# A change to a kernel

A Trainium2 kernel in raw Bass. Each change is traced through the code before it is run; then its result is given, and at the end why.

## The inputs

From the reference program:

~~~python
kernel_name = 'mk_decoder_preln_d2_seqx_r8_e7a213'
~~~

The reference program's inputs, by name, type and shape:

~~~text
x: float32 [2, 512, 128]
ctx_1024: float32 [2, 77, 128]
mask_BxSxS2_bk1: bool [2, 512, 77]
mask_Bx1x1xS2_if1: int32 [2, 1, 1, 77]
L0_attn_W_in: float32 [384, 128]
L0_attn_W_out: float32 [128, 128]
L0_attn_W_g1: float32 [128, 128]
L0_attn_W_g2: float32 [128, 128]
L0_attn_ln_w: float32 [128]
L0_xattn_Wq: float32 [128, 128]
L0_xattn_bq: float32 [128]
L0_xattn_Wk: float32 [128, 128]
L0_xattn_bk: float32 [128]
L0_xattn_Wv: float32 [128, 128]
L0_xattn_bv: float32 [128]
L0_xattn_Wo: float32 [128, 128]
L0_xattn_bo: float32 [128]
L0_ffn_Wr: float32 [128, 8]
L0_ffn_br: float32 [8]
L0_ffn_W1: float32 [8, 128, 256]
L0_ffn_W3: float32 [8, 128, 256]
L0_ffn_W2: float32 [8, 256, 128]
L1_attn_Wq: float32 [128, 128]
L1_attn_bq: float32 [128]
L1_attn_Wk: float32 [128, 128]
L1_attn_bk: float32 [128]
L1_attn_Wv: float32 [128, 128]
L1_attn_bv: float32 [128]
L1_xattn_Wq: float32 [128, 128]
L1_xattn_bq: float32 [128]
L1_xattn_Wk: float32 [128, 128]
L1_xattn_bk: float32 [128]
L1_xattn_Wv: float32 [128, 128]
L1_xattn_bv: float32 [128]
L1_xattn_Wo: float32 [128, 128]
L1_xattn_bo: float32 [128]
L1_ffn_Wr: float32 [128, 8]
L1_ffn_W1: float32 [8, 128, 512]
L1_ffn_b1: float32 [8, 512]
L1_ffn_W2: float32 [8, 512, 128]
L1_ffn_b2: float32 [8, 128]
~~~

## The kernel

This version passes the check below. Parts that the changes do not touch are left out, as marked.

~~~python
from collections import namedtuple
from contextlib import ExitStack
import numpy as np
import concourse.bass as bass
from concourse import mybir
ALU = mybir.AluOpType
ACT = mybir.ActivationFunctionType
AX = mybir.AxisListType
F32 = mybir.dt.float32
F32R = mybir.dt.float32r
BF16 = mybir.dt.bfloat16
U32 = mybir.dt.uint32
I32 = mybir.dt.int32
U8 = mybir.dt.uint8
B, S, D = 2, 512, 128
P = 128
TPB = S // P
NT = B * TPB
KEYS, H, HD = 77, 16, 8
HK = H * KEYS
NCH = -(-HK // P)
LASTR = HK - (NCH - 1) * P
NHC = 3
# ... lines 24 to 28 left out
LEVELS = 8
# ... lines 30 to 32 left out
HEAD_BASE = (0, 5, 10)
# ... lines 34 to 40 stand in the diff
LN_X, LN_GLA, LN_X0, LN_F0, LN_ATT, LN_X1, LN_F1 = range(7)
LN_AT = {kb: n for n, kb in enumerate([
# ... lines 43 to 46 left out
UNITS = [(b, e) for b in range(B) for e in range(E0)]
LEVEL_BANK = ((5, 6), (7, 4))
VREP_BANK = (3, 1)
A_TILES = ((0,), (1, 3), (2,))
A_COLS = (S, S, 2 * P)
A_PLACE = {0: (0, 0), 1: (1, 0), 3: (1, 3 * P), 2: (2, 0)}
A_BANK = ((5, 5, 5, 5, 5, 5, 5), (5, 3, 4, 5, 6, 3, 5))
def columns(*parts):
    at, out = 0, {}
# ... lines 56 to 59 left out
EARLY, EARLY_N = columns(("win", 3 * D), ("wg1", D), ("wg2", D), ("wout", D), ("lnw", 1), ("ident", P))
GLA_MASK_N = LEVELS * P
WORK, WORK_N = columns(
# ... lines 63 to 67 left out
    ("bo0", D), ("bo1", D), ("abv", D), ("br0", E0), ("b2", E1 * D),
# ... lines 69 to 75 stand in the diff
            return ctx.enter_context(nc.sbuf_tensor(name, shape, dt))
# ... lines 77 to 88 left out
        def wk(name, lo=0, n=None):
            at, size = WORK[name]
            return work_sb[:, at + lo:at + (size if n is None else lo + n)]
        def ea(name, lo=0, n=None):
            at, size = EARLY[name]
            return early_sb[:, at + lo:at + (size if n is None else lo + n)]
        def hf(name, rows=P):
            at, size = HALF[name]
            return half_sb[0:rows, at:at + size].bitcast(BF16)
        def arena(name, cols):
            offset = -(-nc.sbuf_base // 32) * 32
# ... lines 100 to 116 left out
        keyrows_sb = sb("keyrows_sb", [P, B, NCH], I32)
# ... lines 118 to 124 stand in the diff
        rowmax = sb("rowmax", [P, H])
# ... lines 126 to 132 left out
        two = sb("two", [P, 3, NT])
# ... lines 134 to 151 left out
        region_d, offset_d = arena("region_d", nx + nh + 2 * B * D)
        xd = region_d[:, 0:nx].rearrange("p (e b c) -> p e b c", e=E1, b=B)
# ... lines 154 to 164 stand in the diff
        names = """early_in glam_in work_in half_in masks_in ffn0_in ffn1_in out_done
        x_in0 x_in1 stats moments logvar rstd normed turned nT
# ... lines 167 to 174 stand in the diff
        a_q a_k a_qk a_v av_ready a_score a_raw a_pmax a_max a_gmax a_nmax a_exp a_sum a_gsum a_rtot a_pv x_att
# ... lines 176 to 180 left out
        seq = lambda t, b: t[:, b * S:(b + 1) * S]
        ident = ea("ident")
        def total(level, b):
            if level == 0:
                return seq(decay, b)
# ... lines 186 to 193 stand in the diff
            sp.dma_start(early_sb[:, :], early).then_inc(s.early_in, 16)
            sp.dma_start(X[:, TPB:NT, :], x[1].rearrange("(j p) d -> p j d", p=P)).then_inc(s.x_in1, 16)
            sp.dma_start(glam[:, 0:GLA_MASK_N], glamask).then_inc(s.glam_in, 16)
            sp.dma_start(work_sb[:, :], work).then_inc(s.work_in, 16)
            sp.wait_ge(s.work_in, 16)
# ... lines 199 to 223 stand in the diff
                             X[:, b * TPB:(b + 1) * TPB, :]).then_inc(s.out_done, 16)
            sp.wait_ge(s.out_done, 16 * B)
        @block.gpsimd
        def _(pool):
            pool.dma_start(half_sb[:, :], half).then_inc(s.half_in, 16)
# ... lines 229 to 234 stand in the diff
                    if lv == 1:
                        pool.wait_ge(s.f_ready, b + 1)
                        pool.wait_ge(s.k_ready, b + 1)
                    else:
                        pool.wait_ge(s.tot_step, B * (lv - 2) + b + 1)
                    t = total(lv - 1, b).rearrange("p (n two) -> p n two", two=2)
                    pool.tensor_tensor(total(lv, b), t[:, :, 0], t[:, :, 1], ALU.mult).then_inc(s.tot_step, 1)
                    pool.wait_ge(s.level_mm, B * lv + b + 1)
                    seg = 1 << (lv - 1)
# ... lines 244 to 260 stand in the diff
                        pool.tensor_tensor(
                            kblk[0:rows, l, b, g * GH * PK:(g + 1) * GH * PK].rearrange("p (h k) -> p h k", h=GH),
                            kstack[0:rows, g, at:at + PK].rearrange("p (one k) -> p one k", one=1).broadcast_to([rows, GH, PK]),
                            wk("stackmask")[0:rows, :].rearrange("p (h one) -> p h one", one=1).broadcast_to([rows, GH, PK]), ALU.mult)
                    pool.tensor_copy(kblk[0:last_rows, l, b, full * GH * PK:],
                                     kstack[0:last_rows, full, at:at + PK]).then_inc(s.kblk_ready, 1)
            def add_bias(l, b):
                pool.wait_ge(s.normed, LN_AT[LN_X1 if l else LN_X0, b] + 1)
                xs = X[:, b * TPB:(b + 1) * TPB, :]
                bo = wk("bo1" if l else "bo0").rearrange("p (one d) -> p one d", one=1).broadcast_to([P, TPB, D])
                pool.tensor_tensor(xs, xs, bo, ALU.add).then_inc(s.x_bias, 1)
            def attention(b):
                pool.wait_ge(s.a_max, b + 1)
# ... lines 274 to 283 stand in the diff
                pool.wait_ge(s.disp, j + 1)
                if j == 0:
                    pool.wait_ge(s.pT, 3 * 2 * NT)
                pool.tensor_tensor(
                    wdisp[:, j, :, :], disp[:, j, :, :],
                    coef[:, j, :].rearrange("p (e one) -> p e one", one=1).broadcast_to([P, E1, CAP]),
                    ALU.mult).then_inc(s.wdisp, 1)
        @block.scalar
        def _(act):
            def ln_rstd(k, b):
# ... lines 294 to 297 left out
                act.activation(logvar[:, :], moments[:, :, 1], ACT.Ln, bias=tiny[:, 0:1]).then_inc(s.logvar, 1)
# ... lines 299 to 303 left out
            act.wait_ge(s.setup, 1)
# ... lines 305 to 308 left out
            for b in range(B):
# ... lines 310 to 315 left out
                act.copy(seq(g1T, b), bank[2][:, :]).then_inc(s.g1_ready, 1)
                act.wait_ge(s.p_v, b + 1)
                act.copy(seq(v, b), bank[3][:, :]).then_inc(s.v_ready, 1)
                act.wait_ge(s.p_gate, b + 1)
                act.activation(seq(gate, b), bank[4][:, :], ACT.Sigmoid).then_inc(s.gate_ready, 1)
# ... lines 321 to 328 stand in the diff
                act.copy(seq(khat, b)[:, 0:3 * P], bank[2 * b][:, 0:3 * P]).then_inc(s.khat_ready, 1)
            for b in range(B):
                ln_rstd(LN_GLA, b)
                ln_out(LN_GLA, b, scale=ea("lnw"))
# ... lines 333 to 340 stand in the diff
                    act.activation(seq(aqT, b), bank[A_BANK[b][0]][:, :], ACT.Identity, bias=wk("abq")).then_inc(s.a_q, 1)
                elif part == 1:
                    act.wait_ge(s.a_qk, 2 * b + 2)
                    act.activation(seq(akT, b), bank[A_BANK[b][1]][:, :], ACT.Identity, bias=wk("abk")).then_inc(s.a_k, 1)
                elif part < 5:
                    k = part - 2
                    act.wait_ge(s.a_score, 3 * b + k + 1)
                    act.copy(expo[:, b, k, 0:A_COLS[k]], bank[A_BANK[b][3 + k]][:, 0:A_COLS[k]]).then_inc(s.a_raw, 1)
# ... lines 349 to 359 left out
            def cross(l):
                for i in range(NT + 2):
                    if l == 0:
# ... lines 363 to 369 stand in the diff
                        if i == 1:
# ... lines 371 to 376 stand in the diff
                        if k == 2 and i >= 2:
                            g = l * NT + i - 2
                            act.wait_ge(s.hT, g + 1)
                            act.activation(headsT[:, :], bank[7][:, 0:P], ACT.Identity, bias=wk(f"bv{l}")).then_inc(s.hT_ready, 1)
                        if 1 <= i <= NT:
                            g = l * NT + i - 1
                            if g and k == 0:
                                act.wait_ge(s.pv, g)
                            act.wait_ge(s.pT, 3 * g + k + 1)
                            pt = bank[3 + (3 * g + k) % 2]
                            if k < 2:
                                act.copy(ptT[:, 4 * k:4 * k + 4, :].rearrange("p c q -> p (c q)"), pt[:, :]).then_inc(s.pT_ready, 1)
# ... lines 389 to 394 stand in the diff
                        act.activation(probs[:, g % 2, :], probs[:, g % 2, :], ACT.Exp, scale=XSCALE).then_inc(s.exp_ready, 1)
# ... lines 396 to 401 stand in the diff
                        if i == 5:
                            ln_rstd(LN_F1, 0)
                        if i == 0:
                            ln_out(LN_ATT, 1)
                            for part in range(5):
# ... lines 407 to 409 left out
                        if i == 3:
                            query(1, 1)
                        if i == 8:
                            router_exp(0)
# ... lines 414 to 419 stand in the diff
            ln_rstd(LN_F0, 1)
            for i in range(len(UNITS)):
# ... lines 422 to 453 left out
                    attention(0, 5)
# ... lines 455 to 460 stand in the diff
            def dispatched(b):
                for hf_ in range(2):
                    act.wait_ge(s.xd, 2 * b + hf_ + 1)
                    act.copy(xd[:, 4 * hf_:4 * hf_ + 4, b, :],
# ... lines 465 to 470 left out
            for n in range(E1 * B):
                e, b = n // B, n % B
                act.wait_ge(s.dpT, n + 1)
                act.copy(dpT[:, b, e, :], bank[b][0:CAP, :]).then_inc(s.dpT_ready, 1)
        @block.vector
        def _(dve):
# ... lines 477 to 509 left out
            for lv in range(LEVELS):
                for b in range(B):
                    i = B * lv + b
                    dve.wait_ge(s.level_mm, i + 1)
                    if lv == 0:
                        dve.wait_ge(s.f_ready, b + 1)
                        dve.tensor_tensor(seq(qp, b), seq(qp, b), seq(decay, b), ALU.mult).then_inc(s.qp_step, 1)
                    else:
                        seg = 1 << (lv - 1)
                        if lv >= 2:
                            dve.wait_ge(s.tot_step, B * (lv - 2) + b + 1)
# ... lines 521 to 523 left out
                        left = left.rearrange("p (n one) -> p n one", one=1).broadcast_to([P, S // (2 * seg), seg])
                        dve.tensor_tensor(qv, qv, left, ALU.mult).then_inc(s.qp_step, 1)
                    if lv:
                        dve.wait_ge(s.level_kept, i - B + 1)
                    dve.copy_predicated(
# ... lines 529 to 534 stand in the diff
                    u = bank[2 * b][:, c * P:(c + 1) * P]
                    if c == 0:
                        dve.tensor_copy(state[:, b, 0, :], u).then_inc(s.state_ready, 1)
                    else:
# ... lines 539 to 541 left out
                        dve.scalar_tensor_tensor(out=state[:, b, c, :], in0=state[:, b, c - 1, :],
                                                 scalar=total(LEVELS - 1, b)[:, c:c + 1], in1=u,
                                                 op0=ALU.mult, op1=ALU.add).then_inc(s.state_ready, 1)
            dve.wait_ge(s.work_in, 16)
            dve.wait_ge(s.masks_in, 48)
            dve.tensor_scalar(keep1[:, :, :], keyrows_sb[:, :, :], 0.0, None, ALU.not_equal).then_inc(s.rowm, 1)
            dve.tensor_scalar(maskrow[:, :], keymask_sb[:, :], 0.0, -1e18, ALU.is_equal, ALU.mult).then_inc(s.maskrow, 1)
            dve.tensor_copy(maskT0[:, :], padmask_sb[:, :].bitcast(U8)).then_inc(s.maskT, 1)
            dve.wait_ge(s.rowm, 1)
# ... lines 551 to 564 left out
            for b in range(B):
                dve.wait_ge(s.vrep, b + 1)
                for l in range(2):
                    m = wk("rowmask") if l == 0 else rowm1[:, b, :]
                    m = m.rearrange("p (n one) -> p n one", one=1)
                    pv = bank[VREP_BANK[b]][:, 0:NCH * 2 * NHC * HD].rearrange("p (c l n) -> p c l n", c=NCH, l=2)[:, :, l, :]
# ... lines 571 to 574 left out
                    dve.tensor_copy(vblk[:, l, b, :, HD:HD + 1], m).then_inc(s.vb_ready, 1)
# ... lines 576 to 586 left out
            def query_rest(l, b):
# ... lines 588 to 594 stand in the diff
                dve.wait_ge(s.r_mm, n + 1)
                lg = bank[5][:, 0:TPB * E0].rearrange("p (j e) -> p j e", j=TPB)
                if k == 0:
                    dve.tensor_tensor(logits[:, tb, :], lg, wk("br0").rearrange("p (one e) -> p one e", one=1).broadcast_to([P, TPB, E0]),
                                      ALU.add).then_inc(s.logit, 1)
# ... lines 600 to 606 left out
                if k == 0:
                    dve.tensor_tensor(two[:, 0, tb], top[:, tb, 1], top[:, tb, 0], ALU.subtract).then_inc(s.diff, 1)
                else:
                    dve.tensor_tensor(coef[:, tb, :], logits[:, tb, :], top[:, tb, 0:1].broadcast_to([P, TPB, E1]),
                                      ALU.subtract).then_inc(s.b_shift, 1)
# ... lines 612 to 661 left out
            def attention(b, part):
                if part == 0:
                    dve.wait_ge(s.a_v, b + 1)
                    dve.tensor_tensor(av_sb[:, b * TPB:(b + 1) * TPB, :], bank[A_BANK[b][2]][:, :].rearrange("p (j d) -> p j d", j=TPB),
                                      wk("abv").rearrange("p (one d) -> p one d", one=1).broadcast_to([P, TPB, D]),
                                      ALU.add).then_inc(s.av_ready, 1)
# ... lines 668 to 673 left out
                elif part == 2:
                    dve.wait_ge(s.a_exp, 3 * b + 3)
                    dve.tensor_reduce(asum[:, b, 3:4], asum[:, b, 0:3], AX.X, ALU.add).then_inc(s.a_sum, 1)
                else:
# ... lines 678 to 682 left out
                    dve.scalar_tensor_tensor(out=xs, in0=bank[A_BANK[b][6]][:, :], scalar=rtot[:, b:b + 1], in1=xs,
                                             op0=ALU.mult, op1=ALU.add).then_inc(s.x_att, 1)
            def cross(l):
# ... lines 686 to 691 stand in the diff
                            dve.wait_ge(s.pT, 3 * (g - 1))
                        for k, (n, h0) in enumerate(zip(HEADS_OF_BANK, HEAD_BASE)):
                            dve.wait_ge(s.score, 3 * g + k + 1)
                            sc = bank[k][:, 0:n * PK].rearrange("p (h k) -> p h k", h=n)[:, :, 0:KEYS]
                            dve.tensor_reduce(rowmax[:, h0:h0 + n], sc, AX.X, ALU.max).then_inc(s.rmax, 1)
                            dve.wait_ge(s.rmax, 3 * g + k + 1)
                            dve.tensor_tensor(
# ... lines 699 to 706 stand in the diff
                        pvv = bank[6][:, 0:H * (HD + 1)].rearrange("p (h f) -> p h f", h=H)
                        if g:
                            dve.wait_ge(s.heads_r, g)
                        dve.reciprocal(rsum[:, :], pvv[:, :, HD]).then_inc(s.rsum_r, 1)
                        dve.wait_ge(s.rsum_r, g + 1)
                        if g:
                            dve.wait_ge(s.hT, g)
                        dve.tensor_tensor(heads[:, :, :], pvv[:, :, 0:HD],
                                          rsum[:, :].rearrange("p (h one) -> p h one", one=1).broadcast_to([P, H, HD]),
                                          ALU.mult).then_inc(s.heads_r, 1)
                    if i >= 2:
# ... lines 718 to 720 left out
                        dve.tensor_tensor(X[:, i - 2, :], X[:, i - 2, :], bank[7][:, P:2 * P], ALU.add).then_inc(s.x_res, 1)
                    if l == 0:
                        if i == 0:
                            dve.wait_ge(s.x_gla, B)
# ... lines 725 to 730 stand in the diff
                        if i == 6:
# ... lines 732 to 759 left out
            for i in range(len(UNITS) + 1):
# ... lines 761 to 795 left out
                if i == E0 + 5:
# ... lines 797 to 802 stand in the diff
            dve.wait_ge(s.x_res, 2 * NT)
# ... lines 804 to 831 left out
        def _(pe):
            def mm(o, l, r, start=True, stop=True, **kw):
                return pe.matmul(o, lhsT=l, rhs=r, start=start, stop=stop, **kw)
# ... lines 835 to 872 left out
            for lv in range(LEVELS):
                for b in range(B):
                    i = B * lv + b
                    if lv == 0:
                        pe.wait_ge(s.k_ready, b + 1)
                        pe.wait_ge(s.q_ready, b + 1)
# ... lines 879 to 889 left out
                both = work_sb[:, WORK["ctx0"][0]:WORK["ctx0"][0] + 6 * KEYS].rearrange("p (b n) -> p b n", b=B)
                if lv == 0:
                    pe.wait_ge(s.work_in, 16)
                    pe.wait_ge(s.g1_ready, B)
# ... lines 894 to 899 stand in the diff
                    pe.wait_ge(s.k_ready, B)
                    wv = work_sb[:, WORK["wv0"][0]:WORK["wv0"][0] + 2 * D].rearrange("p (l d) -> p l d", l=2)
                    for c in range(NCH):
                        n = 2 * NHC * HD
                        last = mm(bank[VREP_BANK[b]][:, c * n:(c + 1) * n].rearrange("p (l f) -> p l f", l=2),
# ... lines 905 to 911 stand in the diff
                    last = pe.transpose(bank[2 * b][:, c * P:(c + 1) * P], tile(ks, b * TPB + c), ident)
                last.then_inc(s.khat_T, 1)
            for b in range(B):
                pe.wait_ge(s.khat_ready, b + 1)
                for c in range(3):
                    mm(bank[2 * b][:, c * P:(c + 1) * P], tile(khat, b * TPB + c), tile(v, b * TPB + c)).then_inc(s.upd, 1)
# ... lines 918 to 929 left out
            for b in range(B):
                ln(LN_GLA, b)
                turned(LN_GLA, b)
                for j in range(TPB):
                    last = mm(bank[2 * b][:, j * P:(j + 1) * P], tile(nT, b * TPB + j), ea("wout"))
                last.then_inc(s.p_out, 1)
# ... lines 936 to 941 stand in the diff
                    last = mm(bank[5][:, j * E0:(j + 1) * E0], tile(nT, b * TPB + j), wk(f"wr{l}"))
                last.then_inc(s.r_mm, 1)
            def attention(b, part):
                o = bank[A_BANK[b][part]]
                if part == 0:
                    turned(LN_ATT, b)
                    mm(o[:, :], wk("aq"), seq(nT, b)).then_inc(s.a_qk, 1)
                elif part == 1:
                    if b == 0:
                        pe.wait_ge(s.a_q, b + 1)
                    mm(o[:, :], wk("ak"), seq(nT, b)).then_inc(s.a_qk, 1)
# ... lines 953 to 958 left out
                elif part < 6:
# ... lines 960 to 966 left out
                    for kt in A_TILES[k]:
                        at, n, q0 = A_PLACE[kt][1], S - kt * P, b * S + kt * P
# ... lines 969 to 974 left out
                else:
                    pe.wait_ge(s.a_exp, 3 * b + 3)
                    pe.wait_ge(s.av_ready, b + 1)
                    for j in range(TPB):
                        for kt in range(j + 1):
                            k, at = A_PLACE[kt]
                            c = at + (j - kt) * P
                            last = mm(o[:, j * P:(j + 1) * P], expo[:, b, k, c:c + P], av_sb[:, b * TPB + kt, :],
                                      start=(kt == 0), stop=(kt == j))
# ... lines 984 to 993 stand in the diff
                                pe.wait_ge(s.probs_ready, 3 * (g - 1) + k + 1)
                            at = 0
                            for gr in ((k,) if k < 2 else (2, 3)):
                                rows, m = 3 * GROUPS[gr][1] + l, GROUPS[gr][1] // HD * PK
# ... lines 998 to 1002 left out
                                at += m
                            last.then_inc(s.score, 1)
                    done = l * NT + max(i - 2, 0)
                    if l == 0:
# ... lines 1007 to 1013 stand in the diff
                            router(0, 0)
# ... lines 1015 to 1030 left out
                    for k in range(3):
                        if k == 2 and i >= 2:
                            g = l * NT + i - 2
                            pe.wait_ge(s.heads_r, g + 1)
# ... lines 1035 to 1037 left out
                            pe.transpose(bank[7][:, 0:P], heads[:, :, :].rearrange("p h f -> p (h f)"), ident).then_inc(s.hT, 1)
                        if 1 <= i <= NT:
                            g, b = l * NT + i - 1, (i - 1) // TPB
                            if k == 0:
                                pe.wait_ge(s.exp_ready, g + 1)
                            n = 3 * g + k
                            if n >= 2:
                                pe.wait_ge(s.pT_ready, n - 1)
                            for c in range(4 * k, min(4 * k + 4, NCH)):
                                rows = P if c < NCH - 1 else LASTR
# ... lines 1048 to 1053 stand in the diff
                            pe.wait_ge(s.heads_r, g)
                        for c in range(NCH):
                            if c % 4 == 0:
                                pe.wait_ge(s.pT_ready, 3 * g + c // 4 + 1)
                            rows = P if c < NCH - 1 else LASTR
                            lo = HLO[c] * (HD + 1)
                            last = mm(bank[6][:, lo:lo + NHC * (HD + 1)], ptT[0:rows, c, :],
                                      vblk[0:rows, l, b, c * NHC:(c + 1) * NHC, :].rearrange("p h f -> p (h f)"),
                                      start=(c == 0), stop=(c == NCH - 1), skip_group_check=True)
                        last.then_inc(s.pv, 1)
                    if i >= 2:
# ... lines 1065 to 1070 stand in the diff
                        if i == 8:
# ... lines 1072 to 1081 left out
            query(0, 0)
            pe.wait_ge(s.x_gla, B)
# ... lines 1084 to 1089 stand in the diff
                if i < len(UNITS):
                    b, e = UNITS[i]
# ... lines 1092 to 1122 left out
                if i >= 1:
# ... lines 1124 to 1127 left out
                    for j in range(TPB):
                        for c in range(C0):
                            last = mm(bank[4][:, j * P:(j + 1) * P], hid[:, (i - 1) % 2, c, j * P:(j + 1) * P],
                                      ffn0_sb[:, e, 2, c * P:(c + 1) * P], start=(c == 0), stop=(c == C0 - 1))
# ... lines 1132 to 1137 stand in the diff
                for half_ in range(2):
# ... lines 1139 to 1189 left out
def constants():
    r = np.arange(P)
    levels = np.zeros((P, LEVELS, P), np.float32)
    levels[r, 0, r] = 1.0
    for lv in range(1, LEVELS):
        seg = 1 << (lv - 1)
        key, query = r[:, None] // seg, r[None, :] // seg
        levels[:, lv, :] = (query == key + 1) & (key % 2 == 0)
    head = np.ones((P, GH), np.float32)
    head[0:3 * GH * HD] = (r[0:3 * GH * HD, None] % (GH * HD)) // HD == np.arange(GH)[None, :]
    rows = np.zeros((P, NCH, NHC), np.float32)
    for c in range(NCH):
        for k in range(NHC):
            rows[:, c, k] = (P * c + r) // KEYS == HLO[c] + k
    both = lambda n, base=0.0: np.broadcast_to(np.arange(n, dtype=np.float32) + np.float32(base), (P, n))
    half = np.zeros((P, HALF_N), np.float32)
    def put(name, a):
        at, n = HALF[name]
        half[:a.shape[0], at:at + n] = a
    put("ident", np.eye(P))
    put("below", r[:, None] < r[None, :])
# ... lines 1211 to 1222 stand in the diff
        out = np.zeros((P, total), np.float32)
        for name, (at, n) in index.items():
            out[:, at:at + n] = values[name]
        return out
    early = pack(EARLY, EARLY_N, {
# ... lines 1228 to 1230 left out
    work = pack(WORK, WORK_N, {
# ... lines 1232 to 1244 left out
    ffn0 = np.stack([a["L0_ffn_W1"].transpose(1, 0, 2), a["L0_ffn_W3"].transpose(1, 0, 2), chunks(a["L0_ffn_W2"], C0)], 2)
    ffn1 = np.stack([a["L1_ffn_W1"].transpose(1, 0, 2), chunks(a["L1_ffn_W2"], C1)], 2)
    padmask = a["mask_BxSxS2_bk1"].transpose(2, 0, 1).reshape(KEYS, B * S).copy().view(np.uint32)
    key = a["mask_Bx1x1xS2_if1"].reshape(B, KEYS)
# ... lines 1249 to 1255 stand in the diff
    out = nc.dram_tensor("out", (B, S, D), F32, kind="ExternalOutput").ap()
    program(nc, *args, out)
    r = run_bass_kernel_spmd(nc, [{f"in_{n}": v for n, v in arrays.items()}], core_ids=[0])
    return r.results[0]["out"]
~~~

## The check

Each version is built for the chip and then run in the instruction-level simulator with its race detector on. The run must end, and the outputs must be finite and agree with the reference within bounds. A version can fail by a data race, a semaphore race, a deadlock, NaN or inf, wrong values, a read of memory that it has not written, or a refusal by the build. The simulator fills memory that was never written with NaN and refuses most reads of bytes that still belong to an earlier tile.

## Change 1, to the kernel above

~~~diff
--- before.py
+++ after.py
@@ -34,7 +34,10 @@
 PK = KEYS + 1
 GH = 5
 GROUPS = [(g * GH * HD, min(GH * HD, D - g * GH * HD)) for g in range(-(-H // GH))]
-Q_PARTS, K_PARTS = ("hi", "hi", "lo"), ("hi", "lo", "hi")
+GROUP_COLS = [6 * n for _, n in GROUPS]
+Q_WINDOWS, K_WINDOWS = (2, 0), (1, 3)
+STACK_BANKS = {(0, 0): (3, 4, 6, 1), (0, 1): (5, 5, 5, 5), (1, 0): (3, 2, 1, 0), (1, 1): (5, 3, 4, 6)}
+BY_DVE = {lb: () if lb == (0, 1) else (1, 3) for lb in STACK_BANKS}
 HLO = [min(P * c // KEYS, H - NHC) for c in range(NCH)]
 XSCALE = float(HD) ** -0.5
 ASCALE = float(D) ** -0.5
@@ -69,7 +72,7 @@
     ("stackmask", GH), ("rowmask", NCH * NHC), ("slots", CAP), ("experts", E0),
 )
 HALF, HALF_N = columns(("ident", P), ("below", P), ("ones", P), ("future", P), ("maskout", H * PK))
-def program(nc, x, early, glamask, work, half, padmask, keymask, keyrows, ffn0, ffn1, out):
+def program(nc, x, early, glamask, work, half, padmask, keymask, keyrows, selection, ffn0, ffn1, out):
     ctx = ExitStack()
     with ctx:
         def sb(name, shape, dt=F32):
@@ -118,7 +121,6 @@
         keymask_sb = sb("keymask_sb", [1, B * PK], I32)
         padmask_sb = sb("padmask_sb", [KEYS, NT * P // 4], U32)
         maskT0 = sb("maskT0", [KEYS, NT * P], BF16)
-        kT = sb("kT", [P, 2 * B * PK])
         qhi = sb("qhi", [P, S], F32R)
         qlo = sb("qlo", [P, S], F32R)
         ptT = sb("ptT", [P, NCH, P])
@@ -154,11 +156,10 @@
         h1 = region_d[:, nx:nx + nh].rearrange("p (i c n) -> p i c n", i=2, c=C1)
         y1 = region_d[0:CAP, nx + nh:].rearrange("p (i b d) -> p i b d", i=2, b=B)
         nk = 2 * B * PK
-        khi = nc.alloc_sbuf_tensor_at("khi", [P, nk], F32R, offset=offset_d)
-        klo = nc.alloc_sbuf_tensor_at("klo", [P, nk], F32R, offset=offset_d + 4 * nk)
-        kstack = nc.alloc_sbuf_tensor_at("kstack", [P, len(GROUPS), nk], F32R, offset=offset_d + 8 * nk)
-        maskrow = nc.alloc_sbuf_tensor_at("maskrow", [1, B * PK], F32R, offset=offset_d + 24 * nk)
-        onesrow = nc.alloc_sbuf_tensor_at("onesrow", [1, S], F32, offset=offset_d + 28 * nk)
+        ns = sum(GROUP_COLS)
+        kstack = nc.alloc_sbuf_tensor_at("kstack", [P, len(GROUPS), nk], F32R, offset=offset_d)
+        pick = nc.alloc_sbuf_tensor_at("pick", [P, ns], F32R, offset=offset_d + 16 * nk)
+        maskrow = nc.alloc_sbuf_tensor_at("maskrow", [1, B * PK], F32R, offset=offset_d + 16 * nk + 4 * ns)
         qstack = [nc.alloc_sbuf_tensor_at(f"qstack{b}", [P, len(GROUPS), S], F32R,
                                           offset=offset_a + 4 * (6 * NT * P + b * len(GROUPS) * S)) for b in range(B)]
         bank = [ctx.enter_context(nc.psum_tensor(f"bank{i}", [P, 512], F32)) for i in range(8)]
@@ -167,8 +168,8 @@
         p_lg p_q p_g1 p_v p_gate f_ready k_ready sigq q_ready g1_ready v_ready gate_ready
         A_zero level_mm level_kept qp_step ks_step tot_step khat_T khat_ready upd state_ready
         o_ready og_ready x_gla p_out
-        kT_mm kT_ready vrep vb_ready kblk_ready setup maskrow onesrow rowm maskT
-        k_split k_stacked q_mm q_hi q_lo q_stacked score score_free rmax probs_ready exp_ready pT pT_ready pv heads_r rsum_r hT hT_ready
+        kT_mm kT_ready vrep vb_ready kblk_ready setup pick_in k_row maskrow ones_row rowm maskT
+        k_hi k_lo k_pick k_stack q_mm q_hi q_lo q_pick q_stack_act q_stack_dve score score_free rmax probs_ready exp_ready pT pT_ready pv heads_r rsum_r hT hT_ready
         wo x_bias x_res
         r_mm logit top topi topf diff ediff one w1 w2 eq1 coef_p coef
         gu act hid down x_ffn act_free
@@ -186,8 +187,16 @@
             at = sum(NT * P >> i for i in range(1, level))
             n = S >> level
             return totals[:, at + b * n:at + (b + 1) * n]
-        def stacked(n):
-            return 16 * len(GROUPS) * (3 * n + max(n - B, 0))
+        def window(g, w):
+            f0, n = GROUPS[g]
+            at = sum(GROUP_COLS[:g]) + w * n
+            return pick[:, at:at + 3 * n]
+        PAIRS = ((0, 0), (0, 1), (1, 0), (1, 1))
+        def by_act(n, g=0):
+            return sum(len(GROUPS) - len(BY_DVE[lb]) for lb in PAIRS[:n]) + sum(
+                j not in BY_DVE[PAIRS[n]] for j in range(g))
+        def by_dve(n):
+            return sum(len(BY_DVE[lb]) for lb in PAIRS[:n])
         @block.sync
         def _(sp):
             sp.dma_start(X[:, 0:TPB, :], x[0].rearrange("(j p) d -> p j d", p=P)).then_inc(s.x_in0, 16)
@@ -199,25 +208,9 @@
             sp.dma_start(ffn0_sb[:, :, :, :], ffn0.rearrange("p (e m i) -> p e m i", e=E0, m=3)).then_inc(s.ffn0_in, 16)
             sp.wait_ge(s.ffn0_in, 16)
             sp.dma_start(ffn1_sb[:, :, :, :], ffn1.rearrange("p (e m i) -> p e m i", e=E1, m=2)).then_inc(s.ffn1_in, 16)
-            sp.wait_ge(s.k_split, 2)
             sp.wait_ge(s.maskrow, 1)
-            sp.wait_ge(s.onesrow, 1)
             for g, (f0, n) in enumerate(GROUPS):
-                for p, part in enumerate(K_PARTS):
-                    sp.dma_start(kstack[p * n:(p + 1) * n, g, :].bitcast(F32), (khi if part == "hi" else klo)[f0:f0 + n, :].bitcast(F32)).then_inc(s.k_stacked, 16)
-                sp.dma_start(kstack[3 * n:3 * n + 1, g, nk // 2:].bitcast(F32), maskrow[:, :].bitcast(F32)).then_inc(s.k_stacked, 16)
-            for l in range(2):
-                for b in range(B):
-                    sp.wait_ge(s.q_lo, 2 * l + b + 1)
-                    if l == 0 and b == 0:
-                        sp.wait_ge(s.og_ready, B)
-                        sp.wait_ge(s.upd, 3 * B)
-                    for g, (f0, n) in enumerate(GROUPS):
-                        for p, part in enumerate(Q_PARTS):
-                            sp.dma_start(qstack[b][p * n:(p + 1) * n, g, :].bitcast(F32),
-                                         (qhi if part == "hi" else qlo)[f0:f0 + n, :].bitcast(F32)).then_inc(s.q_stacked, 16)
-                        if l == 1:
-                            sp.dma_start(qstack[b][3 * n:3 * n + 1, g, :].bitcast(F32), onesrow[:, :]).then_inc(s.q_stacked, 16)
+                sp.dma_start(kstack[3 * n:3 * n + 1, g, nk // 2:].bitcast(F32), maskrow[:, :].bitcast(F32)).then_inc(s.k_row, 16)
             for b in range(B):
                 sp.wait_ge(s.final, b + 1)
                 sp.dma_start(out[b].rearrange("(j p) d -> p j d", p=P),
@@ -229,6 +222,7 @@
             pool.dma_start(padmask_sb[:, :], padmask).then_inc(s.masks_in, 16)
             pool.dma_start(keymask_sb[:, :], keymask).then_inc(s.masks_in, 16)
             pool.dma_start(keyrows_sb[:, :, :], keyrows).then_inc(s.masks_in, 16)
+            pool.dma_start(pick[:, :], selection).then_inc(s.pick_in, 16)
             pool.memset(A, 0.0).then_inc(s.A_zero, 1)
             for lv in range(1, LEVELS):
                 for b in range(B):
@@ -244,17 +238,14 @@
                     kv = seq(ks, b).rearrange("p (n two g) -> p n two g", two=2, g=seg)[:, :, 0, :]
                     right = t[:, :, 1].rearrange("p (n one) -> p n one", one=1).broadcast_to([P, S // (2 * seg), seg])
                     pool.tensor_tensor(kv, kv, right, ALU.mult).then_inc(s.ks_step, 1)
-            pool.memset(onesrow[:, :], 1.0).then_inc(s.onesrow, 1)
-            pool.wait_ge(s.kT_ready, 1)
-            pool.tensor_copy(khi[:, :], kT[:, :]).then_inc(s.k_split, 1)
-            pool.wait_ge(s.k_split, 1)
-            pool.tensor_tensor(klo[:, :], kT[:, :], khi[:, :], ALU.subtract).then_inc(s.k_split, 1)
             pool.wait_ge(s.work_in, 16)
-            pool.wait_ge(s.k_stacked, 16 * 4 * len(GROUPS))
+            pool.wait_ge(s.k_stack, len(GROUPS))
             full = len(GROUPS) - 1
             for l in range(2):
                 rows = 3 * GH * HD + l
                 last_rows = 3 * GROUPS[-1][1] + l
+                if l:
+                    pool.wait_ge(s.k_row, 16 * len(GROUPS))
                 for b in range(B):
                     at = (l * B + b) * PK
                     for g in range(full):
@@ -274,10 +265,19 @@
                 pool.partition_all_reduce(gmax[:, b:b + 1], amax[:, b, 3:4], P, bass.bass_isa.ReduceOp.max).then_inc(s.a_gmax, 1)
                 pool.wait_ge(s.a_sum, b + 1)
                 pool.partition_all_reduce(gsum[:, b:b + 1], asum[:, b, 3:4], P, bass.bass_isa.ReduceOp.add).then_inc(s.a_gsum, 1)
+            def ones_row(b):
+                pool.tensor_scalar(
+                    qstack[b][:, :, :].rearrange("p g (j t) -> p (g j) t", j=TPB),
+                    ident.rearrange("p (one t) -> p one t", one=1).broadcast_to([P, len(GROUPS) * TPB, P]),
+                    0.0, 1.0, ALU.mult, ALU.add).then_inc(s.ones_row, 1)
             add_bias(0, 0)
             add_bias(0, 1)
+            pool.wait_ge(s.score, 3 * TPB)
+            ones_row(0)
             attention(0)
             add_bias(1, 0)
+            pool.wait_ge(s.down, len(UNITS))
+            ones_row(1)
             attention(1)
             add_bias(1, 1)
             for j in range(NT):
@@ -321,8 +321,11 @@
             act.wait_ge(s.kT_mm, 1)
             for l in range(2):
                 cols = slice(l * B * PK, (l + 1) * B * PK)
-                last = act.activation(kT[:, cols], bank[2][:, cols], ACT.Identity, bias=wk(f"bk{l}"))
-            last.then_inc(s.kT_ready, 1)
+                last = act.activation(qhi[:, cols], bank[2][:, cols], ACT.Identity, bias=wk(f"bk{l}"))
+            last.then_inc(s.k_hi, 1)
+            for g, (f0, n) in enumerate(GROUPS):
+                act.wait_ge(s.k_pick, g + 1)
+                act.copy(kstack[0:3 * n, g, :], bank[2 * (g % 2)][0:3 * n, 0:nk]).then_inc(s.k_stack, 1)
             act.preload_act_table_set("natural_log_exp_and_others")
             for b in range(B):
                 act.wait_ge(s.khat_T, b + 1)
@@ -333,8 +336,14 @@
             def query(l, b):
                 act.wait_ge(s.q_mm, 2 * l + b + 1)
                 if 2 * l + b:
-                    act.wait_ge(s.q_stacked, stacked(2 * l + b))
+                    act.wait_ge(s.q_pick, len(GROUPS) * (2 * l + b))
                 act.activation(qhi[:, :], bank[5][:, :], ACT.Identity, bias=wk(f"bq{l}")).then_inc(s.q_hi, 1)
+            def stack(l, b, g):
+                n = GROUPS[g][1]
+                act.wait_ge(s.q_pick, len(GROUPS) * (2 * l + b) + g + 1)
+                if l:
+                    act.wait_ge(s.ones_row, b + 1)
+                act.copy(qstack[b][0:3 * n, g, :], bank[STACK_BANKS[l, b][g]][0:3 * n, :]).then_inc(s.q_stack_act, 1)
             def attention(b, part):
                 if part == 0:
                     act.wait_ge(s.a_qk, 2 * b + 1)
@@ -363,7 +372,7 @@
                         if i == 2:
                             ln_out(LN_X0, 1)
                         if i == 3:
-                            query(0, 1)
+                            stack(0, 1, 0)
                         if i == 7:
                             ln_out(LN_F0, 0)
                     else:
@@ -371,6 +380,9 @@
                             attention(1, 5)
                         if i == 3:
                             ln_out(LN_X1, 1)
+                        if i == 4:
+                            stack(1, 1, 0)
+                            stack(1, 1, 2)
                         if i == 7:
                             ln_out(LN_F1, 0)
                     for k in range(3):
@@ -389,6 +401,8 @@
                             else:
                                 act.copy(ptT[:, 8, :], pt[:, 0:P])
                                 act.copy(ptT[0:LASTR, 9, :], pt[0:LASTR, P:2 * P]).then_inc(s.pT_ready, 1)
+                        if (l, i) == (0, 3):
+                            stack(0, 1, k + 1)
                     if i < NT:
                         g = l * NT + i
                         act.wait_ge(s.probs_ready, 3 * g + 3)
@@ -396,6 +410,8 @@
                     if l == 0:
                         if i == 0:
                             ln_rstd(LN_X0, 1)
+                        if i == 2:
+                            query(0, 1)
                         if i == 5:
                             ln_rstd(LN_F0, 0)
                     if l == 1:
@@ -414,6 +430,8 @@
             ln_rstd(LN_X0, 0)
             ln_out(LN_X0, 0)
             query(0, 0)
+            stack(0, 0, 0)
+            stack(0, 0, 2)
             cross(0)
             act.wait_ge(s.diff, 1)
             act.activation(two[:, 1, 0:TPB], two[:, 0, 0:TPB], ACT.Exp).then_inc(s.ediff, 1)
@@ -455,6 +473,8 @@
                 if i == E0 + 5:
                     act.preload_act_table_set("natural_log_exp_and_others")
                     ln_rstd(LN_X1, 0)
+            stack(1, 0, 0)
+            stack(1, 0, 2)
             act.preload_act_table_set("natural_log_exp_and_others")
             ln_rstd(LN_ATT, 1)
             cross(1)
@@ -529,6 +549,13 @@
                         seq(A, b).rearrange("p (j t) -> p j t", j=TPB),
                         tile(glam, lv).rearrange("p (one t) -> p one t", one=1).broadcast_to([P, TPB, P]).bitcast(U32),
                         bank[LEVEL_BANK[lv % 2][b]][:, :].rearrange("p (j t) -> p j t", j=TPB)).then_inc(s.level_kept, 1)
+                if lv == 1:
+                    dve.wait_ge(s.k_hi, 1)
+                    for l in range(2):
+                        cols = slice(l * B * PK, (l + 1) * B * PK)
+                        last = dve.scalar_tensor_tensor(out=qlo[:, cols], in0=bank[2][:, cols], scalar=wk(f"bk{l}"), in1=qhi[:, cols],
+                                                        op0=ALU.add, op1=ALU.subtract)
+                    last.then_inc(s.k_lo, 1)
             for c in range(3):
                 for b in range(B):
                     dve.wait_ge(s.upd, 3 * (b + 1))
@@ -588,7 +615,15 @@
                 dve.wait_ge(s.q_hi, 2 * l + b + 1)
                 dve.scalar_tensor_tensor(out=qlo[:, :], in0=bank[5][:, :], scalar=wk(f"bq{l}"), in1=qhi[:, :],
                                          op0=ALU.add, op1=ALU.subtract).then_inc(s.q_lo, 1)
+            def stack(l, b):
+                for g in BY_DVE[l, b]:
+                    n = GROUPS[g][1]
+                    dve.wait_ge(s.q_pick, len(GROUPS) * (2 * l + b) + g + 1)
+                    if l:
+                        dve.wait_ge(s.ones_row, b + 1)
+                    dve.tensor_copy(qstack[b][0:3 * n, g, :], bank[STACK_BANKS[l, b][g]][0:3 * n, :]).then_inc(s.q_stack_dve, 1)
             query_rest(0, 0)
+            stack(0, 0)
             def router(k, b):
                 n = B * k + b
                 tb = slice(b * TPB, (b + 1) * TPB)
@@ -686,6 +721,8 @@
                 for i in range(NT + 2):
                     if l == 1 and i == NT + 1:
                         softmax_all(0)
+                    if (l, i) == (1, 4):
+                        stack(1, 1)
                     if i < NT:
                         g = l * NT + i
                         if g >= 2:
@@ -699,8 +736,6 @@
                                 probs[:, g % 2, h0 * KEYS:(h0 + n) * KEYS].rearrange("p (h k) -> p h k", h=n), sc,
                                 rowmax[:, h0:h0 + n].rearrange("p (h one) -> p h one", one=1).broadcast_to([P, n, KEYS]),
                                 ALU.subtract).then_inc(s.probs_ready, 1)
-                    if (l, i) == (0, 3):
-                        query_rest(0, 1)
                     if 1 <= i <= NT:
                         g = l * NT + i - 1
                         dve.wait_ge(s.pv, g + 1)
@@ -725,6 +760,8 @@
                             ln_moments(LN_X0, 1, X)
                         if i == 1:
                             ln_norm(LN_X0, 1, X)
+                        if i == 2:
+                            query_rest(0, 1)
                         if i == 5:
                             dve.wait_ge(s.x_res, TPB)
                             ln_moments(LN_F0, 0, X)
@@ -797,6 +834,7 @@
                     ln_norm(LN_X1, 0, X)
                 if i == E0 + 7:
                     query_rest(1, 0)
+            stack(1, 0)
             dve.wait_ge(s.x_ffn, len(UNITS))
             ln(LN_ATT, 1, X)
             cross(1)
@@ -894,6 +932,17 @@
                     for l in range(2):
                         last = mm(bank[2][:, l * B * PK:(l + 1) * B * PK].rearrange("p (b k) -> p b k", b=B), wk(f"wk{l}"), both[:, :, 0:PK])
                     last.then_inc(s.kT_mm, 1)
+                if 3 <= lv <= 4:
+                    pe.wait_ge(s.pick_in, 16)
+                    pe.wait_ge(s.k_lo, 1)
+                    pe.wait_ge(s.q_ready, B)
+                    for g in (2 * lv - 6, 2 * lv - 5):
+                        if g >= 2:
+                            pe.wait_ge(s.k_stack, g - 1)
+                        n = GROUPS[g][1]
+                        for w, src in zip(K_WINDOWS, (qhi, qlo)):
+                            last = mm(bank[2 * (g % 2)][0:3 * n, 0:nk], window(g, w), src[:, 0:nk], start=(src is qhi), stop=(src is qlo))
+                        last.then_inc(s.k_pick, 1)
                 if 1 <= lv <= 2:
                     b = lv - 1
                     pe.wait_ge(s.v_ready, B)
@@ -905,7 +954,7 @@
                                   both[:, b, P * c % KEYS:P * c % KEYS + P], wv[:, :, HLO[c] * HD:(HLO[c] + NHC) * HD])
                     last.then_inc(s.vrep, 1)
             pe.wait_ge(s.q_ready, B)
-            pe.wait_ge(s.kT_ready, 1)
+            pe.wait_ge(s.k_stack, len(GROUPS))
             for b in range(B):
                 pe.wait_ge(s.ks_step, B * (LEVELS - 2) + b + 1)
                 for c in range(3):
@@ -936,6 +985,15 @@
             def query(l, b):
                 turned(LN_X1 if l else LN_X0, b)
                 mm(bank[5][:, :], wk(f"wq{l}"), seq(nT, b)).then_inc(s.q_mm, 1)
+            def stack(l, b, groups=range(len(GROUPS))):
+                pe.wait_ge(s.q_lo, 2 * l + b + 1)
+                for g in groups:
+                    n = GROUPS[g][1]
+                    o = bank[STACK_BANKS[l, b][g]][0:3 * n, :]
+                    if (l, b) == (0, 1) and g:
+                        pe.wait_ge(s.q_stack_act, by_act(2 * l + b, g))
+                    mm(o, window(g, Q_WINDOWS[0]), qhi[:, :], stop=False)
+                    mm(o, window(g, Q_WINDOWS[1]), qlo[:, :], start=False).then_inc(s.q_pick, 1)
             def router(l, b):
                 turned(LN_F1 if l else LN_F0, b)
                 for j in range(TPB):
@@ -984,10 +1042,15 @@
                     last.then_inc(s.a_pv, 1)
             def cross(l):
                 for i in range(NT + 2):
+                    if (l, i) == (1, TPB):
+                        pe.wait_ge(s.pT_ready, 3 * (NT + i - 1))
+                        pe.wait_ge(s.heads_r, NT + i - 1)
+                        stack(1, 1)
                     if i < NT:
                         g, b = l * NT + i, i // TPB
                         if i % TPB == 0:
-                            pe.wait_ge(s.q_stacked, stacked(2 * l + b + 1))
+                            pe.wait_ge(s.q_stack_act, by_act(2 * l + b + 1))
+                            pe.wait_ge(s.q_stack_dve, by_dve(2 * l + b + 1))
                             pe.wait_ge(s.kblk_ready, 2 * l + b + 1)
                         for k, (n, h0) in enumerate(zip(HEADS_OF_BANK, HEAD_BASE)):
                             if g:
@@ -1007,7 +1070,7 @@
                         if i == 2:
                             ln(LN_X0, 1, done)
                         if i == 3:
-                            query(0, 1)
+                            stack(0, 1, (0,))
                         if i == 7:
                             ln(LN_F0, 0, done)
                         if i == 8:
@@ -1048,6 +1111,8 @@
                                 last = pe.transpose(bank[3 + n % 2][0:rows, (c % 4) * P:(c % 4 + 1) * P],
                                                     probs[:, g % 2, c * P:c * P + rows], ident)
                             last.then_inc(s.pT, 1)
+                        if (l, i) == (0, 3):
+                            stack(0, 1, (k + 1,))
                     if 1 <= i <= NT:
                         g, b = l * NT + i - 1, (i - 1) // TPB
                         if g:
@@ -1065,6 +1130,8 @@
                         g = l * NT + i - 2
                         pe.wait_ge(s.hT_ready, g + 1)
                         mm(bank[7][:, P:2 * P], headsT[:, :], wk(f"wo{l}")).then_inc(s.wo, 1)
+                    if (l, i) == (0, 2):
+                        query(0, 1)
                     if l == 1:
                         if i == 3:
                             query(1, 1)
@@ -1084,6 +1151,7 @@
             pe.wait_ge(s.half_in, 16)
             pe.wait_ge(s.maskT, 1)
             pe.wait_ge(s.vb_ready, 2 * B)
+            stack(0, 0)
             cross(0)
             pe.wait_ge(s.ffn0_in, 16)
             for i in range(len(UNITS) + 1):
@@ -1132,6 +1200,7 @@
                     last.then_inc(s.down, 1)
                 if i == E0 + 2:
                     attention(0, 2)
+            stack(1, 0)
             cross(1)
             def dispatch(b):
                 pe.wait_ge(s.disp, (b + 1) * TPB)
@@ -1211,12 +1280,16 @@
     put("ones", np.ones((P, P)))
     put("future", np.where(r[None, :] < r[:, None], -1e30, 0.0))
     put("maskout", np.tile(-1e18 * np.eye(KEYS, PK), (1, H)))
-    return levels.reshape(P, -1), head, rows.reshape(P, -1), both, (half.view(np.uint32) >> 16).astype(np.uint16)
+    selection = np.zeros((P, sum(GROUP_COLS)), np.float32)
+    for g, (f0, n) in enumerate(GROUPS):
+        for f in range(n):
+            selection[f0 + f, sum(GROUP_COLS[:g]) + np.array([2 * n + f, 3 * n + f])] = 1.0
+    return selection, levels.reshape(P, -1), head, rows.reshape(P, -1), both, (half.view(np.uint32) >> 16).astype(np.uint16)
 def kernel(**a):
     import concourse.bacc as bacc
     from concourse.bass_utils import run_bass_kernel_spmd
     a = {k: np.asarray(v) for k, v in a.items()}
-    levels, head, rows, both, half = constants()
+    selection, levels, head, rows, both, half = constants()
     row = lambda v: np.broadcast_to(v.reshape(1, -1), (P, v.size))
     col = lambda v: v.reshape(P, 1)
     def pack(index, total, values):
@@ -1249,7 +1322,7 @@
     keyrows = key[:, np.arange(NCH * P) % KEYS].reshape(B, NCH, P).transpose(2, 0, 1)
     arrays = {
         "x": a["x"], "early": early, "glamask": levels, "work": work, "half": half, "padmask": padmask,
-        "keymask": key[:, np.arange(PK) % KEYS].reshape(1, B * PK), "keyrows": keyrows, "ffn0": ffn0.reshape(P, -1), "ffn1": ffn1.reshape(P, -1)}
+        "keymask": key[:, np.arange(PK) % KEYS].reshape(1, B * PK), "keyrows": keyrows, "selection": selection, "ffn0": ffn0.reshape(P, -1), "ffn1": ffn1.reshape(P, -1)}
     arrays = {k: np.ascontiguousarray(v) for k, v in arrays.items()}
     nc = bacc.Bacc("TRN2", target_bir_lowering=False, num_devices=1)
     args = [nc.dram_tensor(f"in_{n}", v.shape, mybir.dt.from_np(v.dtype), kind="ExternalInput").ap() for n, v in arrays.items()]
~~~

### Trace

1. Hunks in order.
- Constants: `GROUP_COLS`, the windows, `STACK_BANKS`, `BY_DVE` replace `Q_PARTS`/`K_PARTS`.
- `program` gains `selection`. `kT`, `khi`, `klo`, `onesrow` go; `kstack`, `pick`, `maskrow` are re-placed in region_d.
- Semaphores: k_split/k_stacked/q_stacked/onesrow go; pick_in, k_row, ones_row, k_hi, k_lo, k_pick, k_stack, q_pick, q_stack_act, q_stack_dve come.
- Sync: stacking DMAs removed except the mask row.
- Pool: DMA of `pick`, new kblk waits, `ones_row(b)`.
- Act: K into `qhi`, copies into `kstack`, `stack`, `query(0,1)` moved to i=2.
- DVE: K low part after lv 1, `stack`, `query_rest(0,1)` moved.
- PE: K picks at lv 3 and 4, `stack`, new cross waits.
- Host: `selection` array.

2. Window arithmetic. GROUPS are (0,40),(40,40),(80,40),(120,8); GROUP_COLS 240,240,240,48, so ns=768. Ones stand at local columns 2n+f and 3n+f.
- Q high, w=2, columns 2n..5n: ones at f and n+f. Q low, w=0, columns 0..3n: one at 2n+f. Stack is (hi,hi,lo).
- K high, w=1, columns n..4n: ones at n+f and 2n+f. K low, w=3: one at f. Stack is (lo,hi,hi).
Does the changed K order break the product? The terms are hi·lo + hi·hi + lo·hi, the same three as before with (hi,lo,hi). The values hold.

3. Layout. nk=312. kstack takes 4992 bytes, pick 3072, maskrow 624: 8688 bytes against 28·312+2048=10784 before, so it fits. Does `pick` meet a later tenant? It is read until `stack(1, 1)` in cross(1). xd and h1 alias it, but act's `dispatched` and PE's `dispatch` come after `cross(1)` on their queues, and xd is copied only after `act.wait_ge(s.xd, ...)`. No overlap.

4. `pool.dma_start(pick[:, :], selection)` goes F32 to F32R. The Trainium skill's DMA page says a float32r destination always casts and a cast needs GpSimd; this is the Pool queue. PE waits `pick_in, 16` before the first window read. Legal and ordered.

5. K phase. PE writes bank 2 at lv 0 (`kT_mm`); act waits it and writes qhi[:,0:312], incrementing k_hi. DVE waits k_hi at the end of lv 1, reads bank 2 and qhi, writes qlo, increments k_lo. Is there a cycle? Act reaches this after its per-batch loop, whose PE work precedes the level loop; PE needs neither k_hi nor k_lo before lv 3. No cycle.
At lv 3 PE waits k_lo, so both reads of bank 2 are over before g=1 writes it. Bank 0 for g=0: q_ready is waited, and lv 0 waited k_ready. The exact first tenants are left out, but the later `khat_T` transposes into bank 0 lean on the same q_ready.
At lv 4, g=2 (bank 0) waits k_stack≥1 and g=3 (bank 2) waits ≥2: the copies of groups 0 and 1. The transposes wait k_stack 4. All bank reuses are covered.

6. kstack rows. Act writes 0:120 (0:24 for g=3); the DMA writes row 120 (24), columns 156 up. Pool at l=0 reads 3n rows after k_stack 4; at l=1 it reads 3n+1 after k_row 64, the full sum of four DMAs. The row's columns cover at=156 and 234. Nothing is read unwritten, and no partial DMA count is relied on.

7. First Q stack. PE `stack(0, 0)` comes after query(0,0), x_gla and vb_ready 4, and waits q_lo 1. Banks 3, 4, 6, 1: vb_ready 4 closes the VREP reads of 3 and 1; levels and GLA output on 4 and 6 precede x_gla. Act drains g=0 and 2 (q_pick≥1, 3), DVE g=1 and 3 (≥2, 4). Cross waits by_act(1)=2 and by_dve(1)=2 before scores write bank 1.
The removed sync waits og_ready and upd protected qstack's older tenants: q_pick comes from PE after its own upd matmuls and after x_gla, which needs the gated output. The protection survives transitively.
`qhi` in query(0,0) replaces K data: act has itself waited k_pick 4, so PE's reads are finished; qlo follows q_hi.

8. Batch 1, layer 0. At the end of i=2 PE runs query(0,1), act waits q_pick≥4 and writes qhi, DVE writes qlo. ln and ln_out for LN_X0,1 are at the start of i=2, so `turned` can be met.
At i=3 PE stacks g=0 into bank 5 after q_lo 2; act waits q_pick 5. In the k loop g=1,2,3 wait q_stack_act by_act(1,g)=3,4,5. Could PE and act block each other? Act's copy of g=0 precedes its k loop (count 3); each later copy follows pT for the same k, which PE issues before that stack. At k=2, act waits hT before copying, and PE issues hT before pT after needing only count 4 from act's k=0. No cycle. i=4 waits 6 and 2.

9. `by_act(4)`: the second sum ranges over `range(0)`, so `PAIRS[4]` is never evaluated. Totals are 2, 6, 8, 10 for act and 2, 2, 4, 6 for DVE, equal to the copies issued.

10. Ones rows. `ones_row(0)` waits score 12, meaning g=0..3 have read qstack[0]. It fills the whole tile with ident·0+1=1 in SBUF, legal for Pool, starting at partition 0. Stack copies for l=1 wait ones_row b+1, then overwrite rows below 3n, leaving row 3n at 1. `ones_row(1)` waits down = len(UNITS), after all cross(0) matmuls on PE. Does Pool's order lock? attention(0), add_bias(1,0) and down complete in the layer-0 FFN without ones_row(1); its users are at (1,4). Other tenants of region_a are defined in left-out lines, so whether something else occupies qstack[0] between score 12 and the FFN cannot be seen.

11. `stack(1, 0)`: banks 3,2,1,0 after the last down. PE has consumed the hid of the last unit, whose production read the gate/up banks; those lines are partly left out. q_lo 3 comes from query_rest at E0+7. Cross(1) waits 8 and 4 before scores and before attention(1) uses bank 3.

12. `stack(1, 1)` at i=4: waits pT_ready 3·11=33 and heads_r 11. Transposes up to g=10 have been issued (3·11), and act's i=3 trip copies the last; DVE's i=3 trip gives heads_r 11. So banks 3, 4 and 6 are drained, and bank 5 by q_lo 4. Act and DVE take their copies at the start of i=4, before waiting on its scores. Later pT and pv writes come after PE's 10 and 6 waits. No collision follows.

13. Forecast. The riskiest new access is stacking into the transpose and pv banks 3, 4 and 6 at (1,4); `pe.wait_ge(s.pT_ready, 3 * (NT + i - 1))` and the heads_r wait close it. The remaining doubt is hidden aliasing of region_a under the early ones_row(0), and hidden bank tenants in the FFN. No printed line fails, so a pass is expected.

Verdict before the run: it passes the check (chance of passing: 77 in 100).

### Result

The version passed the check.

## Why change 1 passed

A near version failed with a data race:

~~~text
RaceCondition: Serialization hazard (Pool instruction with Q7 core 6 reading SBUF partitions 96-111 then Pool instruction with Q7 core 0 reading SBUF partitions 96-111): the earlier instruction is Pool instruction #57 and engine Pool is only synchronized with Pool instructions through #43 when the current instruction issues; two Q7 cores both reading, or both writing, the same 16 SBUF partitions at the same time can corrupt data and hang the Pool engine (seen on trn2 hardware). Make the Pool engine wait for the earlier instruction's completion before it issues the current one.
Earlier instruction:
[cut]
~~~

From that version to this one:

~~~diff
--- before.py
+++ after.py
@@ -267,11 +267,8 @@
                 pool.partition_all_reduce(gsum[:, b:b + 1], asum[:, b, 3:4], P, bass.bass_isa.ReduceOp.add).then_inc(s.a_gsum, 1)
             def ones_row(b):
-                for g, (f0, n) in enumerate(GROUPS):
-                    lo = 3 * n // 32 * 32
-                    last = pool.tensor_scalar(
-                        qstack[b][lo:lo + 32, g, :].rearrange("p (j t) -> p j t", j=TPB),
-                        ea("ident")[lo:lo + 32, :].rearrange("p (one t) -> p one t", one=1).broadcast_to([32, TPB, P]),
-                        0.0, 1.0, ALU.mult, ALU.add)
-                last.then_inc(s.ones_row, 1)
+                pool.tensor_scalar(
+                    qstack[b][:, :, :].rearrange("p g (j t) -> p (g j) t", j=TPB),
+                    ident.rearrange("p (one t) -> p one t", one=1).broadcast_to([P, len(GROUPS) * TPB, P]),
+                    0.0, 1.0, ALU.mult, ALU.add).then_inc(s.ones_row, 1)
             add_bias(0, 0)
             add_bias(0, 1)
~~~

The place most likely to break is the new Pool instruction that fills the ones row. In the passing version it is one `pool.tensor_scalar` on `qstack[b][:, :, :]` and `ident`, both starting at partition 0. Core k therefore works on partitions 16k to 16k+15, as it does in the neighbouring `add_bias` and `attention` instructions, whose printed operands also start at 0. Each 16-partition group stays with one core, which finishes its share before its next instruction.

The near version sliced from `lo = 3 * n // 32 * 32`. With n=40, 3n is 120 and lo is 96; with n=8, 3n is 24 and lo is 0. Cores are counted from the start partition, so in the slices at 96 core 0 took partitions 96-111, which core 6 takes in a start-0 instruction. That is the message's pair: core 6 reading 96-111, then core 0. The earlier instruction #57 is likely `add_bias(0, 1)`; the cut message does not name it. `s.score` orders other engines' work, and Pool had synchronised with its own instructions only through #43.

The rule that two cores must not read, or both write, the same 16 partitions unordered comes from the message. The Trainium skill's GPSIMD page adds that consecutive Pool instructions are no barrier between cores. The passing version on a chip: not run.

The trace in hindsight. The forecast was right.

Step 10 came nearest: it noted "legal for Pool, starting at partition 0", which is the fact that saves the version, but it tested ordering against PE's scores and the later stack copies, and Pool's own queue only for a deadlock, and never asked which Q7 core serves which partitions. Step 13 put the main risk at banks 3, 4 and 6; those waits recount correctly (33 and 11, then 10 and 6), but the near failure lay in Pool.

Steps 5, 10 and 11 rested partly on left-out lines: first tenants of bank 0, tenants of region_a, and the FFN's gate and up banks. The pass settles those doubts for the simulator's check.

To carry over. When a change adds Pool compute on a partition slice that does not start at 0, recount which Q7 core gets each 16 partitions. Compare that with the neighbouring Pool instructions and look for a completion wait between them wherever the cores differ.
